# Layer-0 linear attention block: numerator and denominator from one matmul, fused normalisation with shift and scale, and a new stage order on the vector engine

A Trainium2 kernel in raw Bass, reviewed for correctness before it was run.

## The reference

~~~python
import numpy as np
import jax
import jax.numpy as jnp
def _softmax(x, axis=-1):
    return jax.nn.softmax(x, axis=axis)
def _gelu(x):
    return jax.nn.gelu(x, approximate=True)
def _silu(x):
    return jax.nn.silu(x)
def _sigmoid(x):
    return jax.nn.sigmoid(x)
def _layernorm(x, axis=-1, eps=1e-05):
    m = jnp.mean(x, axis=axis, keepdims=True)
    v = jnp.var(x, axis=axis, keepdims=True)
    return (x - m) / jnp.sqrt(v + eps)
def _scatter_add(tgt, idx, src, axis=0):
    return tgt.at[idx].add(src)
def _segment_sum(src, seg, n):
    return jax.ops.segment_sum(src, seg, n)
kernel_name = 'mk_adaln_d2_jaxref_r4_f7faf7'
def setup_inputs(seed: int=0):
    np.random.seed(seed)
    _w = jnp.asarray
    def _L0_attn_setup():
        import jax, jax.numpy as jnp
        import numpy as np
        B, T, C = (4, 1024, 256)
        H = 16
        D = C // H
        EPS = 1e-06
        def _phi(x):
            return jax.nn.elu(x) + 1.0
        key = jax.random.key(seed)
        k1, k2, k3 = jax.random.split(key, 3)
        x = jax.random.normal(k1, (B, T, C), dtype=jnp.float32)
        Wqkv = jax.random.normal(k2, (3 * C, C), dtype=jnp.float32) * (1.0 / np.sqrt(C))
        Wproj = jax.random.normal(k3, (C, C), dtype=jnp.float32) * (1.0 / np.sqrt(C))
        bproj = jnp.zeros((C,), dtype=jnp.float32)
        return {'x': x, 'Wqkv': Wqkv, 'Wproj': Wproj, 'bproj': bproj}
    _L0_attn_in = _L0_attn_setup()
    def _L0_ffn_setup():
        import jax, jax.numpy as jnp
        import numpy as np
        E, D, F = (8, 256, 1024)
        B, S = (4, 512)
        def _layernorm(x, g, b, eps=1e-05):
            mu = jnp.mean(x, axis=-1, keepdims=True)
            var = jnp.var(x, axis=-1, keepdims=True)
            return (x - mu) * jax.lax.rsqrt(var + eps) * g + b
        key = jax.random.key(seed)
        ks = jax.random.split(key, 5)
        return {'input_features': jax.random.normal(ks[0], (B, S, D), jnp.float32), 'centroids': jax.random.normal(ks[1], (E, D), jnp.float32) * 0.1, 'ln_g': jnp.ones((E, D), jnp.float32), 'ln_b': jnp.zeros((E, D), jnp.float32), 'w1': jax.random.normal(ks[2], (E, F, D), jnp.float32) * (1.0 / np.sqrt(D).astype(np.float32)), 'b1': jnp.zeros((E, F), jnp.float32), 'w2': jax.random.normal(ks[3], (E, D, F), jnp.float32) * (1.0 / np.sqrt(F).astype(np.float32)), 'b2': jnp.zeros((E, D), jnp.float32)}
    _L0_ffn_in = _L0_ffn_setup()
    _L0_c = _w((lambda *s: np.random.randn(*s).astype(np.float32) * 0.05)(8, 256))
    _L0_wmod = _w((lambda *s: np.random.randn(*s).astype(np.float32) * 0.05)(256, 6 * 256) * 256 ** (-0.5))
    def _L1_attn_setup():
        import jax, jax.numpy as jnp
        import numpy as np
        import math
        B, S, DM, H = (4, 1024, 256, 16)
        HD = DM // H
        key = jax.random.key(seed)
        ks = jax.random.split(key, 5)
        def xavier(k, shape):
            bound = math.sqrt(6.0 / (shape[0] + shape[1]))
            return jax.random.uniform(k, shape, jnp.float32, -bound, bound)
        return {'x': jax.random.normal(ks[0], (B, S, DM), jnp.float32), 'Wq': xavier(ks[1], (DM, DM)), 'Wk': xavier(ks[2], (DM, DM)), 'Wv': xavier(ks[3], (DM, DM)), 'Wfc': xavier(ks[4], (DM, DM))}
    _L1_attn_in = _L1_attn_setup()
    def _L1_ffn_setup():
        import jax, jax.numpy as jnp
        import numpy as np
        key = jax.random.key(seed)
        k0, k1, k2, k3 = jax.random.split(key, 4)
        B, S, D, F, E = (8, 512, 256, 512, 8)
        x = jax.random.normal(k0, (B, S, D), dtype=jnp.float32)
        Wg = jax.random.normal(k1, (D, E), dtype=jnp.float32) * 0.02
        W1 = jax.random.normal(k2, (E, D, F), dtype=jnp.float32) * 0.02
        W2 = jax.random.normal(k3, (E, F, D), dtype=jnp.float32) * 0.02
        return {'x': x, 'Wg': Wg, 'W1': W1, 'W2': W2}
    _L1_ffn_in = _L1_ffn_setup()
    _L1_c = _w((lambda *s: np.random.randn(*s).astype(np.float32) * 0.05)(8, 256))
    _L1_wmod = _w((lambda *s: np.random.randn(*s).astype(np.float32) * 0.05)(256, 6 * 256) * 256 ** (-0.5))
    _d = {'L0_attn_x': _L0_attn_in['x'], 'L0_attn_Wqkv': _L0_attn_in['Wqkv'], 'L0_attn_Wproj': _L0_attn_in['Wproj'], 'L0_attn_bproj': _L0_attn_in['bproj'], 'L0_ffn_centroids': _L0_ffn_in['centroids'], 'L0_ffn_ln_g': _L0_ffn_in['ln_g'], 'L0_ffn_ln_b': _L0_ffn_in['ln_b'], 'L0_ffn_w1': _L0_ffn_in['w1'], 'L0_ffn_b1': _L0_ffn_in['b1'], 'L0_ffn_w2': _L0_ffn_in['w2'], 'L0_ffn_b2': _L0_ffn_in['b2'], 'L0_c': _L0_c, 'L0_wmod': _L0_wmod, 'L1_attn_Wq': _L1_attn_in['Wq'], 'L1_attn_Wk': _L1_attn_in['Wk'], 'L1_attn_Wv': _L1_attn_in['Wv'], 'L1_attn_Wfc': _L1_attn_in['Wfc'], 'L1_ffn_Wg': _L1_ffn_in['Wg'], 'L1_ffn_W1': _L1_ffn_in['W1'], 'L1_ffn_W2': _L1_ffn_in['W2'], 'L1_c': _L1_c, 'L1_wmod': _L1_wmod}
    _x0 = _d['L0_attn_x']
    _d['L0_attn_x'] = jax.random.normal(jax.random.fold_in(jax.random.key(seed), 1), (8, 512, 256), dtype=_x0.dtype)
    del _x0
    return _d
def reference(L0_attn_x, L0_attn_Wqkv, L0_attn_Wproj, L0_attn_bproj, L0_ffn_centroids, L0_ffn_ln_g, L0_ffn_ln_b, L0_ffn_w1, L0_ffn_b1, L0_ffn_w2, L0_ffn_b2, L0_c, L0_wmod, L1_attn_Wq, L1_attn_Wk, L1_attn_Wv, L1_attn_Wfc, L1_ffn_Wg, L1_ffn_W1, L1_ffn_W2, L1_c, L1_wmod):
    def _L0_attn_ref(x, Wqkv, Wproj, bproj):
        import jax, jax.numpy as jnp
        import numpy as np
        B, T, C = (4, 1024, 256)
        H = 16
        D = C // H
        EPS = 1e-06
        def _phi(x):
            return jax.nn.elu(x) + 1.0
        b, t, c = x.shape
        qkv = jnp.einsum('btc,ec->bte', x, Wqkv)
        qkv = qkv.reshape(b, t, 3, H, D)
        q, k, v = (qkv[:, :, 0], qkv[:, :, 1], qkv[:, :, 2])
        q = _phi(q)
        k = _phi(k)
        kv = jnp.einsum('bnhd,bnhm->bhdm', k, v)
        k_sum = k.sum(axis=1)
        out = jnp.einsum('bnhd,bhdm->bnhm', q, kv)
        normalizer = jnp.einsum('bnhd,bhd->bnh', q, k_sum) + EPS
        out = out / normalizer[..., None]
        out = out.reshape(b, t, c)
        out = jnp.einsum('btc,oc->bto', out, Wproj) + bproj
        return out
    def _L0_ffn_ref(input_features, centroids, ln_g, ln_b, w1, b1, w2, b2):
        import jax, jax.numpy as jnp
        import numpy as np
        E, D, F = (8, 256, 1024)
        B, S = (4, 512)
        def _layernorm(x, g, b, eps=1e-05):
            mu = jnp.mean(x, axis=-1, keepdims=True)
            var = jnp.var(x, axis=-1, keepdims=True)
            return (x - mu) * jax.lax.rsqrt(var + eps) * g + b
        Bf, Sf, Df = input_features.shape
        x = input_features.reshape(-1, Df)
        aff = x @ centroids.T
        assign = jnp.argmax(aff, axis=1)
        order = jnp.argsort(assign)
        xs = x[order]
        es = assign[order]
        alpha = jax.nn.sigmoid(jnp.take_along_axis(aff[order], es[:, None], axis=1))
        nE = centroids.shape[0]
        y = jnp.zeros_like(xs)
        for e in range(nE):
            h = _layernorm(xs, ln_g[e], ln_b[e])
            h = jax.nn.relu(h @ w1[e].T + b1[e])
            ye = xs + h @ w2[e].T + b2[e]
            y = y + jnp.where((es == e)[:, None], ye, 0.0)
        out_sorted = alpha * y + (1.0 - alpha) * xs
        inv = jnp.argsort(order)
        return out_sorted[inv].reshape(Bf, Sf, Df)
    def _L1_attn_ref(x, Wq, Wk, Wv, Wfc):
        import jax, jax.numpy as jnp
        import numpy as np
        import math
        B, S, DM, H = (4, 1024, 256, 16)
        HD = DM // H
        b, s, dm = x.shape
        h, hd = (H, dm // H)
        Q = (x @ Wq.T).reshape(b, s, h, hd)
        K = (x @ Wk.T).reshape(b, s, h, hd)
        V = (x @ Wv.T).reshape(b, s, h, hd)
        scores = jnp.einsum('bshd,bstd->bsht', Q, K) / math.sqrt(hd)
        attn = jax.nn.softmax(scores, axis=-1)
        out = jnp.einsum('bsht,bstd->bshd', attn, V).reshape(b, s, dm)
        return out @ Wfc.T
    def _L1_ffn_ref(x, Wg, W1, W2):
        import jax, jax.numpy as jnp
        import numpy as np
        B, S, D = x.shape
        E = Wg.shape[1]
        T = B * S
        cap = max(1, T // E)
        xt = x.reshape(T, D)
        logits = xt @ Wg
        probs = jax.nn.softmax(logits, axis=-1)
        pT = probs.T
        _, top_idx = jax.lax.top_k(pT, cap)
        sel = jnp.zeros((E, T), dtype=bool).at[jnp.arange(E)[:, None], top_idx].set(True)
        masked = jnp.where(sel, pT, -jnp.inf)
        assigned = sel.any(axis=0)
        tok2exp = jnp.where(assigned, jnp.argmax(masked, axis=0), jnp.argmax(pT, axis=0))
        weights = jnp.take_along_axis(probs, tok2exp[:, None], axis=1)[:, 0]
        out = jnp.zeros_like(xt)
        for e in range(E):
            gate = jnp.where(tok2exp == e, weights, 0.0)
            h = jax.nn.gelu(xt @ W1[e], approximate=False) @ W2[e]
            out = out + gate[:, None] * h
        return out.reshape(B, S, D)
    x = L0_attn_x
    mod = (_silu(L0_c) @ L0_wmod).reshape(L0_c.shape[0], 6, 1, -1)
    sa, ca, ga, sb, cb, gb = (mod[:, 0], mod[:, 1], mod[:, 2], mod[:, 3], mod[:, 4], mod[:, 5])
    ga = (2 * (ga >= 0) - 1) * jnp.maximum(jnp.abs(ga), 0.25)
    gb = (2 * (gb >= 0) - 1) * jnp.maximum(jnp.abs(gb), 0.25)
    h = _layernorm(x, axis=-1) * (1 + ca) + sa
    x = x + ga * _L0_attn_ref(h, L0_attn_Wqkv, L0_attn_Wproj, L0_attn_bproj)
    h = _layernorm(x, axis=-1) * (1 + cb) + sb
    x = x + gb * _L0_ffn_ref(h, L0_ffn_centroids, L0_ffn_ln_g, L0_ffn_ln_b, L0_ffn_w1, L0_ffn_b1, L0_ffn_w2, L0_ffn_b2)
    mod = (_silu(L1_c) @ L1_wmod).reshape(L1_c.shape[0], 6, 1, -1)
    sa, ca, ga, sb, cb, gb = (mod[:, 0], mod[:, 1], mod[:, 2], mod[:, 3], mod[:, 4], mod[:, 5])
    ga = (2 * (ga >= 0) - 1) * jnp.maximum(jnp.abs(ga), 0.25)
    gb = (2 * (gb >= 0) - 1) * jnp.maximum(jnp.abs(gb), 0.25)
    h = _layernorm(x, axis=-1) * (1 + ca) + sa
    x = x + ga * _L1_attn_ref(h, L1_attn_Wq, L1_attn_Wk, L1_attn_Wv, L1_attn_Wfc)
    h = _layernorm(x, axis=-1) * (1 + cb) + sb
    x = x + gb * _L1_ffn_ref(h, L1_ffn_Wg, L1_ffn_W1, L1_ffn_W2)
    return x
_drawn_inputs = setup_inputs
def setup_inputs(seed=0):
    import zlib
    import numpy as np
    out = dict(_drawn_inputs(seed))
    spreads = {'L0_attn_bproj': (0.0, 0.1),
     'L0_ffn_ln_g': (1.0, 0.2),
     'L0_ffn_ln_b': (0.0, 0.536),
     'L0_ffn_b1': (0.0, 0.53),
     'L0_ffn_b2': (0.0, 0.372)}
    factors = {'L1_ffn_Wg': 8.0, 'L1_ffn_W1': 8.0, 'L1_ffn_W2': 8.0}
    for name, (base, spread) in spreads.items():
        noise = np.random.default_rng([zlib.crc32(name.encode()), seed]).standard_normal(out[name].shape)
        drawn = base * np.exp(spread * noise) if base else spread * noise
        out[name] = jnp.asarray(drawn.astype(out[name].dtype))
    for name, factor in factors.items():
        out[name] = (out[name] * factor).astype(out[name].dtype)
    return out
~~~

## The kernel before

This version passed the check below.

Parts that the change does not touch are left out, as marked.

~~~python
from contextlib import ExitStack
import numpy as np
import concourse.bass as bass
from concourse import mybir
ALU = mybir.AluOpType
ACT = mybir.ActivationFunctionType
AX = mybir.AxisListType
F32 = mybir.dt.float32
I32 = mybir.dt.int32
U32 = mybir.dt.uint32
P = 128
B, S, D = 8, 512, 256
T = B * S
NT = T // P
TB = S // P
C = D // P
H, HD = 16, 16
E = 8
F0, F1 = 1024, 512
NTILE = NT + E - 1
CAP = T // E
LN_EPS = 1e-5
ATT_EPS = 1e-6
PROB_BITS = 30
SA, CA, GA, SB_, CB, GB = range(6)
def constants():
# ... lines 27 to 31 left out
    iota_e = np.tile(np.arange(E) - E, (P, 1))
    restart = np.tile((np.arange(E * NT) % NT != 0), (P, 1))
    tile_no = np.tile(np.arange(NTILE + 1), (P, 1))
# ... lines 35 to 38 left out
N_CONST = 4 * P + E + E * NT + NTILE + 1
def two_layer_kernel(nc, a, dbg=None):
    ctx = ExitStack()
    with ctx:
        def sbuf(name, cols, dt=F32):
            return ctx.enter_context(nc.sbuf_tensor(name, [P, cols], dt))
        def sem(name):
            return ctx.enter_context(nc.semaphore(name))
# ... lines 47 to 65 left out
        psall = ctx.enter_context(nc.psum_tensor("psall", [P, 8 * 512], F32))
# ... lines 67 to 84 left out
        mod_d = nc.dram_tensor("mod_rows", [B, 2 * 6 * D], F32).ap()
        slots_in = nc.dram_tensor("slots_in", [NTILE * P, D], F32).ap()
        slots_out = nc.dram_tensor("slots_out", [NTILE * P, D], F32).ap()
# ... lines 88 to 106 left out
        def settle(eng):
            eng.nop(nofuse=True)
        def bc_mid(ap, n):
            return ap.unsqueeze(1).broadcast_to([ap.shape[0], n, ap.shape[1]])
        def bc_last(ap, n):
            return ap.unsqueeze(2).broadcast_to([ap.shape[0], ap.shape[1], n])
        cv = Carve(whi)
# ... lines 114 to 122 left out
        with nc.Block() as block:
            @block.sync
            def _(eng):
# ... lines 126 to 129 left out
                eng.wait_ge(s_z, 1)
                eng.dma_start(slots_in.rearrange("(j p) d -> p j d", p=P), bc_mid(zeros, NTILE)).then_inc(s_zero, 16)
                eng.dma_start(wlo[:, :], a["w1"]).then_inc(s_w1, 16)
                eng.wait_ge(s_mr, 1)
# ... lines 134 to 141 left out
            def _(eng):
# ... lines 143 to 155 left out
                for part in (CA, CB):
                    ch.put(eng.tensor_scalar(mr3[0:B, :, part, :], mr3[0:B, :, part, :], 1.0, None, ALU.add))
                    ch.put(eng.tensor_scalar(modT4[:, :, 2 * part:2 * part + 2, :],
                                             modT4[:, :, 2 * part:2 * part + 2, :], 1.0, None, ALU.add))
                ga3, gs3 = (g[0:B, :].rearrange("p (l d) -> p l d", l=2) for g in (g_abs, g_sgn))
                for part in (GA, GB):
                    g = mr3[0:B, :, part, :]
                    ch.put(eng.tensor_scalar(gs3, g, 0.0, 2.0, ALU.is_ge, ALU.mult))
                    ch.do(eng.scalar_tensor_tensor(ga3, g, -1.0, g, ALU.mult, ALU.max))
                    ch.do(eng.tensor_scalar(ga3, ga3, 0.25, None, ALU.max))
                    ch.do(eng.scalar_tensor_tensor(g, gs3, -1.0, ga3, ALU.add, ALU.mult))
                eng.memset(small[:, 0:1], 0.0).then_inc(s_mr, 1)
            @block.tensor
            def _(eng):
                eng.wait_ge(s_sc, 1)
                c4 = cT.rearrange("p (l c b) -> p l c b", l=2, c=C)
                for l in range(2):
                    for n in range(3):
                        for c in range(C):
                            eng.matmul(ps[3 * l + n][0:B, :], c4[:, l, c, :], wmod[:, l, c, n * 512:(n + 1) * 512],
                                       start=c == 0, stop=c == C - 1)
                    for j in range(12):
                        for c in range(C):
                            last = eng.matmul(ps[6][:, (l * 12 + j) * B:(l * 12 + j + 1) * B],
                                              wmod[:, l, c, j * P:(j + 1) * P], c4[:, l, c, :],
                                              start=c == 0, stop=c == C - 1)
                last.then_inc(s_mm, 1)
        cv = Carve(whi)
        modbc = cv(B * 4 * D).rearrange("p (b j d) -> p b j d", b=B, d=D)
        wqkv = cv(C * 3 * D).rearrange("p (c n) -> p c n", c=C)
        wproj = cv(C * D).rearrange("p (c n) -> p c n", c=C)
        cent = proj_bias[:, D:D + C * E].rearrange("p (c e) -> p c e", c=C)
        bproj = proj_bias[:, 0:D]
        hT = cv(C * S).rearrange("p (c n) -> p c n", c=C)
        n3 = cv(TB * D).rearrange("p (k d) -> p k d", d=D)
        fq = cv(C * S)
        fq3 = fq.rearrange("p (c n) -> p c n", c=C)
        fk = cv(TB * D)
        fk3 = fk.rearrange("p (k d) -> p k d", d=D)
        h3 = cv(TB * D).rearrange("p (k d) -> p k d", d=D)
        oT = cv(C * S).rearrange("p (c n) -> p c n", c=C)
        kvm = [extra[:, c * P:(c + 1) * P] for c in range(C)]
        ksm = [extra[:, 2 * P + c * P // HD:2 * P + (c + 1) * P // HD] for c in range(C)]
        den_sb = extra[:, 3 * P:3 * P + TB * H]
        head_of = blocks.rearrange("p (h d) -> p h d", d=HD)[:, :, 0]
        PH = P // HD
        b_num, b_den = psall[:, 4 * 512:6 * 512], ps[6][:, 0:TB * C * PH]
        stat_sets = [(st[:, :], mv[:, :], rstd[:, :])] + [(small[:, o:o + 6 * TB], small[:, o + 6 * TB:o + 8 * TB], small[:, o + 8 * TB:o + 9 * TB])
                                        for o in (0, 9 * TB)]
        mod_rows4 = mod_d.rearrange("b (l j d) -> b l j d", l=2, d=D)
        def load_modbc(eng, parts):
            for n, (l, j) in enumerate(parts):
                eng.dma_start(modbc[:, :, n, :],
                              mod_rows4[:, l, j, :].unsqueeze(0).broadcast_to([P, B, D])).then_inc(s_modbc, 16)
        names = "mv1 rs1 n nT hT q eq phiq kv ek phik kvo kvm att o oT oTc pr pa mv2 rs2 h mv3 rs3 n2 hTT hTc aff key gh gx"
        ev = {n: sem("a_" + n) for n in names.split()}
        def run(eng, stages, ch=None, per=0):
            def step(s):
                for lag, stage in stages:
                    if not isinstance(s, int) or 0 <= s - lag < B:
                        stage(s - lag)
            step(0)
            step(1)
            with eng.Fori(2, B) as s:
                if ch:
                    ch.loop(s - 2, per)
                step(s)
                if ch:
                    ch.end(B - 2)
            step(B)
            step(B + 1)
        def wait_prev(eng, s, b, per=1):
            if not (isinstance(b, int) and b == 0):
                eng.wait_ge(s, b * per)
        with nc.Block() as block:
            @block.sync
            def _(eng):
                eng.dma_start(wqkv, a["wqkv0"]).then_inc(s_wa, 16)
                eng.dma_start(wproj, a["wproj0"]).then_inc(s_wa, 16)
                eng.dma_start(cent, a["cent"]).then_inc(s_wa, 16)
                eng.dma_start(bproj, a["bproj"].partition_broadcast(P)).then_inc(s_wa, 16)
                load_modbc(eng, [(0, GA), (0, CB), (0, SB_), (0, GB)])
                eng.wait_ge(s_wa, 64)
                eng.wait_ge(s_modbc, 64)
            @block.vector
            def _(eng):
                ch = Chain(eng, "s_va")
                eng.wait_ge(s_x, 16)
                eng.wait_ge(s_cst, 16)
                def xk(b):
                    return [x3[:, bass.ds(b * TB + k, 1), :].rearrange("p o d -> p (o d)") for k in range(TB)]
                def mb(b, j):
                    return modbc[:, bass.ds(b, 1), j, :].broadcast_to([P, TB, D])
                def then(b, name, ins):
                    ins.then_inc(ev[name], 1)
                    eng.wait_ge(ev[name], b + 1)
                def moments(b, which, tiles):
                    st_, mv_, _ = stat_sets[which - 1]
                    settle(eng)
                    for k, ap in enumerate(tiles):
                        last = eng.bn_stats(st_[:, 6 * k:6 * k + 6], ap)
                    ch.do(last)
                    settle(eng)
                    for k in range(TB):
                        last = eng.bn_aggr(mv_[:, 2 * k:2 * k + 2], st_[:, 6 * k:6 * k + 6])
                    last.then_inc(ev[f"mv{which}"], 1)
                def normalize(b, which, outs, ins):
                    _, mv_, rs_ = stat_sets[which - 1]
                    eng.wait_ge(ev[f"rs{which}"], b + 1)
                    for k, (o, i) in enumerate(zip(outs, ins)):
                        last = eng.tensor_scalar(o, i, mv_[:, 2 * k:2 * k + 1], rs_[:, k:k + 1], ALU.subtract, ALU.mult)
                    return last
                def stats_x(b):
                    wait_prev(eng, ev["n"], b)
                    moments(b, 1, xk(b))
                def norm_x(b):
                    wait_prev(eng, ev["nT"], b)
                    normalize(b, 1, [n3[:, k, :] for k in range(TB)], xk(b)).then_inc(ev["n"], 1)
                def phi_q(b):
                    eng.wait_ge(ev["eq"], b + 1)
                    ch.do(eng.tensor_scalar(fq, fq, 1.0, None, ALU.min))
                    for c in range(C):
                        last = eng.scalar_tensor_tensor(fq3[:, c, :], ps[2 + c][:, :], 0.0, fq3[:, c, :], ALU.max, ALU.add)
                    last.then_inc(ev["phiq"], 1)
                def phi_k(b):
                    for k in range(TB):
                        eng.wait_ge(ev["ek"], b * TB + (k + 1))
                        ch.do(eng.tensor_scalar(fk3[:, k, :], fk3[:, k, :], 1.0, None, ALU.min))
                        eng.scalar_tensor_tensor(fk3[:, k, :], ps[k % 2][:, 0:D], 0.0, fk3[:, k, :], ALU.max, ALU.add).then_inc(ev["phik"], 1)
                def mask_kv(b):
                    eng.wait_ge(ev["kvo"], b + 1)
                    wait_prev(eng, ev["att"], b)
                    for c in range(C):
                        eng.tensor_tensor(kvm[c], ps[2 + c][:, 0:P], blocks, ALU.mult)
                        last = eng.tensor_scalar(ksm[c], head_of, ps[2 + c][:, P:P + 1], None, ALU.mult)
                    last.then_inc(ev["kvm"], 1)
                def divide(b):
                    eng.wait_ge(ev["att"], b + 1)
                    ch.do(eng.tensor_scalar(den_sb, b_den, ATT_EPS, None, ALU.add))
                    ch.do(eng.reciprocal(den_sb, den_sb))
                    eng.tensor_tensor(fk.rearrange("p (h d) -> p h d", d=HD), b_num.rearrange("p (h d) -> p h d", d=HD),
                                      bc_last(den_sb, HD), ALU.mult).then_inc(ev["o"], 1)
                def add_attention(b):
                    eng.wait_ge(ev["pr"], b + 1)
                    wait_prev(eng, ev["gx"], b)
                    wait_prev(eng, ev["hTT"], b)
                    then(b, "pa", eng.tensor_tensor(h3, b_num.rearrange("p (k d) -> p k d", d=D), bc_mid(bproj, TB), ALU.add))
                    ch.do(eng.tensor_tensor(h3, h3, mb(b, 0), ALU.mult))
                    xb = x3[:, bass.ds(b * TB, TB), :]
                    ch.do(eng.tensor_tensor(xb, xb, h3, ALU.add))
                    moments(b, 2, xk(b))
                def norm_h(b):
                    ch.do(normalize(b, 2, [h3[:, k, :] for k in range(TB)], xk(b)))
                    ch.do(eng.tensor_tensor(h3, h3, mb(b, 1), ALU.mult))
                    then(b, "h", eng.tensor_tensor(h3, h3, mb(b, 2), ALU.add))
                    moments(b, 3, [h3[:, k, :] for k in range(TB)])
                def norm_rows(b):
                    normalize(b, 3, [rows3[:, bass.ds(b * TB + k, 1), :].rearrange("p o d -> p (o d)") for k in range(TB)],
                              [h3[:, k, :] for k in range(TB)]).then_inc(ev["n2"], 1)
                def keep_scores(b):
                    eng.wait_ge(ev["aff"], b + 1)
                    settle(eng)
                    eng.tensor_copy(key3[:, bass.ds(b * TB, TB), :].rearrange("p k e -> p (k e)"), ps[4][:, 0:TB * E]).then_inc(ev["key"], 1)
                eng.wait_ge(s_wa, 64)
                eng.wait_ge(s_modbc, 64)
                run(eng, [(2, divide), (1, phi_q), (0, stats_x), (2, add_attention), (1, phi_k), (2, norm_h), (1, mask_kv),
                          (0, norm_x), (2, norm_rows), (2, keep_scores)], ch, 14)
            @block.gpsimd
            def _(eng):
                eng.wait_ge(s_modbc, 64)
                def add_h(b):
                    eng.wait_ge(ev["n2"], b + 1)
                    eng.wait_ge(ev["hTT"], b + 1)
                    eng.tensor_tensor(h3, h3, modbc[:, bass.ds(b, 1), 3, :].broadcast_to([P, TB, D]), ALU.mult).then_inc(ev["gh"], 1)
                    eng.wait_ge(ev["gh"], b + 1)
                    xb = x3[:, bass.ds(b * TB, TB), :]
                    eng.tensor_tensor(xb, xb, h3, ALU.add).then_inc(ev["gx"], 1)
                run(eng, [(2, add_h)])
            @block.scalar
            def _(eng):
                eng.preload_act_table_set("natural_log_exp_and_others")
                s_ln = [sem(f"a_ln{i}") for i in range(3)]
                def rstd_of(which):
                    _, mv_, rs_ = stat_sets[which - 1]
                    def stage(b):
                        eng.wait_ge(ev[f"mv{which}"], b + 1)
                        var = mv_.rearrange("p (k s) -> p k s", s=2)[:, :, 1]
                        eng.activation(rs_, var, ACT.Ln, bias=eps_t[:, :]).then_inc(s_ln[which - 1], 1)
                        eng.wait_ge(s_ln[which - 1], b + 1)
                        eng.activation(rs_, rs_, ACT.Exp, scale=-0.5).then_inc(ev[f"rs{which}"], 1)
                    return stage
                def shift_h(b):
                    eng.wait_ge(ev["nT"], b + 1)
                    wait_prev(eng, ev["kv"], b, TB)
# ... lines 350 to 354 left out
                def exp_q(b):
                    eng.wait_ge(ev["q"], b + 1)
                    wait_prev(eng, ev["att"], b)
                    for c in range(C):
                        last = eng.activation(fq3[:, c, :], ps[2 + c][:, :], ACT.Exp)
                    last.then_inc(ev["eq"], 1)
                def keep_kv(tiles):
                    def stage(b):
                        for k in tiles:
                            eng.wait_ge(ev["kv"], b * TB + (k + 1))
                            if k == 0:
                                wait_prev(eng, ev["kvo"], b)
                                wait_prev(eng, ev["oT"], b)
                            eng.activation(vs4[:, k, :, 0:P], ps[k % 2][:, D:2 * D].rearrange("p (c n) -> p c n", c=C), ACT.Copy)
                            eng.activation(fk3[:, k, :], ps[k % 2][:, 0:D], ACT.Exp).then_inc(ev["ek"], 1)
                    return stage
                def copy_oT(b):
                    eng.wait_ge(ev["oT"], b + 1)
                    wait_prev(eng, ev["aff"], b)
                    for c in range(C):
                        last = eng.activation(oT[:, c, :], ps[6 + c][:, :], ACT.Copy)
                    last.then_inc(ev["oTc"], 1)
                def copy_hT(b):
                    eng.wait_ge(ev["hTT"], b + 1)
                    for c in range(C):
                        last = eng.activation(oT[:, c, :], ps[6 + c][:, :], ACT.Copy)
                    last.then_inc(ev["hTc"], 1)
                run(eng, [(1, shift_h), (2, copy_oT), (1, exp_q), (0, rstd_of(1)), (1, keep_kv((0, 1))), (2, rstd_of(2)),
                          (1, keep_kv((2, 3))), (2, rstd_of(3)), (2, copy_hT)])
            @block.tensor
            def _(eng):
                eng.wait_ge(s_cst, 16)
                eng.wait_ge(s_wa, 64)
                def attend(b):
                    eng.wait_ge(ev["kvm"], b + 1)
                    eng.wait_ge(ev["phiq"], b + 1)
                    wait_prev(eng, ev["key"], b)
                    wait_prev(eng, ev["hTc"], b)
                    for k in range(TB):
                        for c in range(C):
                            q = fq3[:, c, k * P:(k + 1) * P]
                            eng.matmul(b_num[:, (k * C + c) * P:(k * C + c + 1) * P], q, kvm[c], start=True, stop=True)
                            last = eng.matmul(b_den[:, (k * C + c) * PH:(k * C + c + 1) * PH], q, ksm[c], start=True, stop=True)
                    last.then_inc(ev["att"], 1)
                def turn(src, at, ready, done, freed):
                    def stage(b):
                        eng.wait_ge(ev[ready], b + 1)
                        freed(b)
                        for k in range(TB):
                            for c in range(C):
                                last = eng.transpose(ps[at + c][:, k * P:(k + 1) * P], src[:, k, c * P:(c + 1) * P], ident)
                        last.then_inc(ev[done], 1)
                    return stage
                turn_n = turn(n3, 0, "n", "nT", lambda b: wait_prev(eng, ev["phik"], b, TB))
                turn_o = turn(fk3, 6, "o", "oT", lambda b: None)
                turn_h = turn(h3, 6, "h", "hTT", lambda b: eng.wait_ge(ev["oTc"], b + 1))
                def q_proj(b):
                    eng.wait_ge(ev["hT"], b + 1)
                    wait_prev(eng, ev["kvm"], b)
                    for j in range(C):
                        for c in range(C):
                            last = eng.matmul(ps[2 + j][:, :], wqkv[:, c, j * P:(j + 1) * P], hT[:, c, :], start=c == 0, stop=c == C - 1)
                    last.then_inc(ev["q"], 1)
                def kv_proj(b):
                    for k in range(TB):
                        if k >= 2:
                            eng.wait_ge(ev["phik"], b * TB + (k - 1))
                        for c in range(C):
                            last = eng.matmul(ps[k % 2][:, :], hT[:, c, k * P:(k + 1) * P], wqkv[:, c, D:3 * D], start=c == 0, stop=c == C - 1)
                        last.then_inc(ev["kv"], 1)
                def kv_sum(b):
                    eng.wait_ge(ev["phiq"], b + 1)
                    eng.wait_ge(ev["phik"], b * TB + TB)
                    for c in range(C):
                        for k in range(TB):
                            last = eng.matmul(ps[2 + c][:, 0:P + 1], fk3[:, k, c * P:(c + 1) * P], vs4[:, k, c, :], start=k == 0, stop=k == TB - 1)
                    last.then_inc(ev["kvo"], 1)
                def project(b):
                    eng.wait_ge(ev["oTc"], b + 1)
                    for k in range(TB):
                        for c in range(C):
                            last = eng.matmul(b_num[:, k * D:(k + 1) * D], oT[:, c, k * P:(k + 1) * P], wproj[:, c, :],
                                              start=c == 0, stop=c == C - 1)
                    last.then_inc(ev["pr"], 1)
                def score(b):
                    eng.wait_ge(ev["hTc"], b + 1)
                    eng.wait_ge(ev["pa"], b + 1)
                    for k in range(TB):
                        for c in range(C):
                            last = eng.matmul(ps[4][:, k * E:(k + 1) * E], oT[:, c, k * P:(k + 1) * P], cent[:, c, :], start=c == 0, stop=c == C - 1)
                    last.then_inc(ev["aff"], 1)
                run(eng, [(2, attend), (1, turn_n), (2, turn_o), (1, q_proj), (2, project), (1, kv_proj), (1, kv_sum),
                          (2, turn_h), (2, score)])
        cv = Carve(whi)
        onehot, eqx, rank, tt, incl, tmp = (cv(NT * E) for _ in range(6))
        gtx, thr_b, sel = (cv(NT * E) for _ in range(3))
        mx, amin, anyt = cv(NT), cv(NT), cv(NT)
        cnt_i, tiles_f, tiles_incl = cv(E, I32), cv(E), cv(E)
        bit, thr, cand, add_i = (cv(E, I32) for _ in range(4))
        part, ngt = cv(E), cv(E)
        texp_f = cv(NTILE + 1)
        cmp = cv((NTILE + 1) * E)
        def te(ap):
            return ap.rearrange("p (t e) -> p t e", e=E)
        def et_as_te(ap):
            return ap.rearrange("p (e t) -> p t e", e=E)
        def prefix_pe(eng, src):
            eng.matmul(ps[0][:, 0:NT * E], before, src, start=True, stop=True)
            return eng.matmul(ps[1][:, 0:NT * E], ones, src, start=True, stop=True)
        def prefix_dve(eng, ch):
            ch.do(eng.tensor_copy(tt.rearrange("p (e t) -> p e t", e=E), ps[1][:, 0:NT * E].rearrange("p (t e) -> p e t", e=E)))
            ch.do(eng.tensor_tensor_scan(incl, restart, tt, 0.0, ALU.mult, ALU.add))
            ch.do(eng.tensor_tensor(tt, incl, tt, ALU.subtract))
            ch.do(eng.tensor_tensor(te(rank), te(ps[0][:, 0:NT * E]), et_as_te(tt), ALU.add))
        def choose(eng, ch):
            ch.do(eng.tensor_reduce(mx, key3, AX.X, ALU.max))
            ch.do(eng.tensor_tensor(te(eqx), key3, bc_last(mx, E), ALU.is_ge))
            ch.do(eng.tensor_tensor(te(eqx), te(eqx), bc_mid(iota_e, NT), ALU.mult))
            ch.do(eng.tensor_reduce(amin, te(eqx), AX.X, ALU.min))
            return eng.tensor_tensor(te(onehot), bc_mid(iota_e, NT), bc_last(amin, E), ALU.is_equal)
        def place(eng, ch):
            prefix_dve(eng, ch)
            total = incl.rearrange("p (e t) -> p e t", e=E)[:, :, NT - 1]
            ch.do(eng.tensor_scalar(cnt_i, total, float(P - 1), None, ALU.add))
            ch.do(eng.tensor_scalar(cnt_i, cnt_i, 7, None, ALU.arith_shift_right))
            ch.do(eng.tensor_copy(tiles_f, cnt_i))
            ch.do(eng.tensor_tensor_scan(tiles_incl, ones[:, 0:E], tiles_f, 0.0, ALU.mult, ALU.add))
            ch.do(eng.tensor_tensor(tiles_f, tiles_incl, tiles_f, ALU.subtract))
            ch.do(eng.tensor_scalar(tiles_f, tiles_f, float(P), None, ALU.mult))
            ch.do(eng.tensor_tensor(te(rank), te(rank), bc_mid(tiles_f, NT), ALU.add))
            ch.do(eng.tensor_tensor(rank, rank, onehot, ALU.mult))
            ch.do(eng.tensor_reduce(amin, te(rank), AX.X, ALU.add))
# ... lines 487 to 651 left out
        def waits0(eng, who):
            if who == "sync":
# ... lines 654 to 656 left out
                eng.dma_start(b1T, a["b1T"]).then_inc(s_bias, 16)
                eng.dma_start(b2bc, a["b2"].unsqueeze(0).broadcast_to([P, E, D])).then_inc(s_bias, 16)
            else:
                eng.wait_ge(s_bias, 64)
# ... lines 661 to 677 left out
        GR = P // 8
# ... lines 679 to 703 left out
        qk_d = [nc.dram_tensor(f"qk_turn{i}", [4 * P, P], F32).ap() for i in range(2)]
        v_d = nc.dram_tensor("v_turn", [NT, P, D], F32).ap()
        o_d = [nc.dram_tensor(f"o_turn{i}", [P, D], F32).ap() for i in range(2)]
# ... lines 707 to 736 left out
        with nc.Block() as block:
            @block.sync
            def _(eng):
# ... lines 740 to 749 left out
                def load_qk(t):
                    eng.wait_ge(s_qst, t.t * 32 + 32)
                    settle(eng)
                    t.wait(eng, c_["ss"], -2)
                    eng.dma_start(qk16[t.par][0:HD], qk_d[t.par].rearrange("(n d) t -> d n t", d=HD)).then_inc(s_qld, 16)
                def load_v(t):
                    if t.after(2):
# ... lines 757 to 762 left out
                def store_o(t):
                    eng.wait_ge(c_["oc"], t.t + 1)
                    eng.dma_start(o_d[t.par].rearrange("(g t) (h d) -> (t h) g d", g=GR, d=HD), oc).then_inc(s_ost, 16)
                def load_o(t):
                    eng.wait_ge(s_ost, t.t * 16 + 16)
# ... lines 768 to 772 left out
            def _(eng):
                eng.memset(vp[0][:, :, HD:HD + 1], 1.0)
                eng.memset(vp[1][:, :, HD:HD + 1], 1.0).then_inc(s_vone, 1)
                eng.memset(ebd[0], 0.0)
                eng.memset(ebd[1], 0.0).then_inc(s_ebz, 1)
# ... lines 778 to 786 left out
                def mask_scores(t):
                    eng.wait_ge(c_["comp"], t.t + 1)
                    s3 = sc[t.par]
                    eng.tensor_tensor(s3, s3, bc_mid(mask, GR), ALU.add).then_inc(c_["msk"], 1)
                token_pipeline(eng, [(5, mask_scores), (0, gather)])
            @block.vector
            def _(eng):
                ch = {}
                eng.wait_ge(s_modbc, 128)
                s_d = {n: sem("cd_" + n) for n in "t1 x1 b1 t2 x2 b2 n2a n2b mx rc".split()}
                def then(t, name, ins):
                    ins.then_inc(s_d[name], 1)
                    eng.wait_ge(s_d[name], t.t + 1)
                def xt(t):
                    return x3[:, bass.ds(t.t, 1), :].rearrange("p o d -> p (o d)")
                def mb(t, j):
                    return modbc[:, bass.ds(t.b, 1), j, :].rearrange("p o d -> p (o d)")
                def moments(t, ln, names, done):
# ... lines 805 to 808 left out
                def add_experts(t):
                    eng.wait_ge(s_gat[t.par], t.pairs * 16 + 16)
                    then(t, "t1", eng.scalar_tensor_tensor(tmp1, fin[t.par], weight[:, bass.ds(t.t, 1)], mb(t, 0), ALU.mult, ALU.mult))
                    eng.tensor_tensor(xt(t), xt(t), tmp1, ALU.add).then_inc(c_["f"], 1)
                    eng.wait_ge(c_["f"], t.t + 1)
                    moments(t, ln1[t.par], "b1", "mv1")
                def add_attention(t):
                    eng.wait_ge(c_["pr"], t.t + 1)
                    eng.tensor_tensor(tmp2, b_pr, mb(t, 1), ALU.mult).then_inc(c_["pa"], 1)
                    eng.wait_ge(c_["pa"], t.t + 1)
                    then(t, "x2", eng.tensor_tensor(xt(t), xt(t), tmp2, ALU.add))
                    moments(t, ln2[t.par], "b2", "mv2")
                def norm1(t):
                    eng.wait_ge(c_["rs1"], t.t + 1)
                    if t.after(1):
                        eng.wait_ge(c_["nT"], t.t)
                    eng.tensor_scalar(n1, xt(t), ln1[t.par][1][:, 0:1], ln1[t.par][2], ALU.subtract, ALU.mult).then_inc(c_["n"], 1)
                def norm2(t):
                    eng.wait_ge(c_["rs2"], t.t + 1)
                    if t.after(1):
                        eng.wait_ge(c_["h1r"], t.t)
                        eng.wait_ge(c_["tH"], t.t)
                    then(t, "n2a", eng.tensor_scalar(h1s, xt(t), ln2[t.par][1][:, 0:1], ln2[t.par][2], ALU.subtract, ALU.mult))
                    then(t, "n2b", eng.tensor_tensor(h1s, h1s, mb(t, 2), ALU.mult))
                    eng.tensor_tensor(h1s, h1s, mb(t, 3), ALU.add).then_inc(c_["h"], 1)
                def keep_logits(t):
                    eng.wait_ge(c_["lg"], t.t + 1)
                    settle(eng)
                    eng.tensor_copy(key3[:, bass.ds(t.t, 1), :].rearrange("p o e -> p (o e)"), b_lg).then_inc(c_["key"], 1)
                def sub_max(t):
                    s3 = sc[t.par]
                    eng.wait_ge(c_["msk"], t.t + 1)
                    then(t, "mx", eng.tensor_reduce(mx1, s3, AX.X, ALU.max))
                    eng.tensor_tensor(s3, s3, bc_last(mx1, 32), ALU.subtract).then_inc(c_["sub"], 1)
                def turn_exp(t):
                    eng.wait_ge(c_["ex"], t.t + 1)
# ... lines 845 to 851 left out
                    last.then_inc(c_["et"], 1)
                def divide(t):
                    eng.wait_ge(c_["pv"], t.t + 1)
                    if t.after(1):
                        eng.wait_ge(s_ost, t.t * 16)
                    then(t, "rc", eng.reciprocal(rs1, b_pv[:, :, HD]))
                    eng.tensor_tensor(oc, b_pv[:, :, 0:HD], bc_last(rs1, HD), ALU.mult).then_inc(c_["oc"], 1)
                token_pipeline(eng, [(2, norm1), (11, norm2), (8, divide), (10, add_attention), (6, turn_exp),
                                     (11, keep_logits), (5, sub_max), (1, add_experts)])
            @block.scalar
            def _(eng):
# ... lines 863 to 882 left out
                def copy_oT(t):
                    eng.wait_ge(c_["tO"], t.t + 1)
                    if t.after(1):
                        eng.wait_ge(c_["pr"], t.t)
                    eng.activation(oTk, b_turn[:, D:2 * D], ACT.Copy).then_inc(c_["oT"], 1)
                def compact(t):
                    eng.wait_ge(c_["ss"], t.t + 1)
# ... lines 890 to 894 left out
                def order_q(t):
                    eng.wait_ge(s_qld, t.t * 16 + 16)
                    t.wait(eng, c_["ss"], -2)
                    eng.activation(qg[t.par][0:HD], qk16[t.par][0:HD, 0:H, :].rearrange("p h t -> p t h"), ACT.Copy).then_inc(c_["qo"], 1)
                def keep_qkv(t):
                    eng.wait_ge(c_["qkv"], t.t + 1)
# ... lines 901 to 912 left out
                def exps(t):
                    eng.wait_ge(c_["sub"], t.t + 1)
                    eng.activation(sc[t.par], sc[t.par], ACT.Exp, scale=HD ** -0.5).then_inc(c_["ex"], 1)
                token_pipeline(eng, [(2, shift_h), (5, compact), (11, keep_h), (3, order_q), (2, keep_qkv), (9, copy_oT),
                                     (1, rstd1), (10, rstd2), (5, exps)])
            @block.tensor
            def _(eng):
# ... lines 920 to 936 left out
                def turn_n(t):
                    eng.wait_ge(c_["n"], t.t + 1)
                    t.wait(eng, c_["oT"], -8)
                    for c in range(C):
                        last = eng.transpose(b_turn[:, c * P:(c + 1) * P], n1[:, c * P:(c + 1) * P], ident)
# ... lines 942 to 948 left out
                def qkv(t):
                    eng.wait_ge(c_["hT"], t.t + 1)
                    if t.after(1):
                        eng.wait_ge(c_["qke"], t.t)
                    t.wait(eng, c_["pa"], -8)
                    for m in range(4):
                        for c in range(C):
# ... lines 956 to 959 left out
                def turn_h(t):
                    eng.wait_ge(c_["h"], t.t + 1)
                    t.wait(eng, c_["hT"], 9)
                    t.wait(eng, c_["oT"], 1)
                    t.wait(eng, c_["h1T"], -1)
                    for c in range(C):
                        last = eng.transpose(b_turn[:, c * P:(c + 1) * P], h1s[:, c * P:(c + 1) * P], ident)
                    last.then_inc(c_["tH"], 1)
                def project(t):
                    eng.wait_ge(c_["oT"], t.t + 1)
                    t.wait(eng, c_["pa"], -1)
                    t.wait(eng, c_["qke"], 7)
                    for c in range(C):
# ... lines 973 to 985 left out
        with nc.Block() as block:
# ... lines 987 to 991 left out
            def _(eng):
                ch = Chain(eng, "s_vq")
                ch.do(eng.tensor_reduce(mx, key3, AX.X, ALU.max))
                eng.tensor_tensor(key3, key3, bc_last(mx, E), ALU.subtract).then_inc(q_sub, 1)
                eng.wait_ge(q_exp, 1)
                ch.do(eng.tensor_reduce(mx, key3, AX.X, ALU.add))
# ... lines 998 to 1014 left out
                eng.tensor_reduce(part, te(gtx).rearrange("p t e -> p e t"), AX.X, ALU.add).then_inc(q_gt, 1)
                eng.tensor_tensor(te(sel), key3, bc_mid(thr_f, NT), ALU.is_equal).then_inc(q_eq, 1)
                eng.wait_ge(q_pe, 1)
                ch.do(eng.tensor_scalar(ngt, ps[2][:, 0:E], -1.0, float(CAP), ALU.mult, ALU.add))
# ... lines 1019 to 1040 left out
            def _(eng):
                with eng.Fori(0, PROB_BITS) as i:
                    eng.wait_ge(q_part, i + 1)
                    eng.matmul(ps[0][:, 0:E], ones, part, start=True, stop=True).then_inc(q_cnt, 1)
                eng.wait_ge(q_gt, 1)
                eng.matmul(ps[2][:, 0:E], ones, part, start=True, stop=True)
# ... lines 1047 to 1070 left out
        with nc.Block() as block:
            @block.sync
            def _(eng):
                eng.dma_start(gb1, mod_rows4[:, 1, GB, :].unsqueeze(0).broadcast_to([P, B, D])).then_inc(z_gb, 16)
                out_b = a["out"].rearrange("(b k p) d -> b p k d", k=TB, p=P)
                with eng.Fori(0, B) as b:
# ... lines 1077 to 1092 left out
            def _(eng):
# ... lines 1094 to 1096 left out
                with eng.Fori(0, B) as b:
                    ch.loop(b, TB)
                    for k in range(TB):
                        xk = x3[:, bass.ds(b * TB + k, 1), :].rearrange("p o d -> p (o d)")
                        eng.wait_ge(z_gat[k], b * 16 + 16)
                        ch.do(eng.scalar_tensor_tensor(fr[k], fr[k], weight[:, bass.ds(b * TB + k, 1)],
                                                       gb1[:, bass.ds(b, 1), :].rearrange("p o d -> p (o d)"), ALU.mult, ALU.mult))
                        eng.tensor_tensor(xk, xk, fr[k], ALU.add).then_inc(z_f, 1)
                    ch.end(B)
def kernel(L0_attn_x, L0_attn_Wqkv, L0_attn_Wproj, L0_attn_bproj, L0_ffn_centroids, L0_ffn_ln_g, L0_ffn_ln_b,
# ... lines 1107 to 1140 left out
    for name, arr in arrays.items():
        arr = np.ascontiguousarray(arr)
        feed["in_" + name] = arr
        aps[name] = nc.dram_tensor("in_" + name, arr.shape, mybir.dt.from_np(arr.dtype), kind="ExternalInput").ap()
    aps["out"] = nc.dram_tensor("out", [T, D], F32, kind="ExternalOutput").ap()
# ... lines 1146 to 1149 left out
~~~

## The change

The masked key-value matrix and the masked key sum now sit side by side in one 136-column operand, so `attend` issues one matmul per tile and channel half instead of two, with each token tile in its own PSUM bank. `norm_h` folds the second layer norm and its modulation into two `scalar_tensor_tensor` passes per tile. The second-moment statistics become their own stage, `stats_sum`. The vector engine's stages are reordered so that `phi_k` runs in two halves around `stats_sum`, matching the two `keep_kv` halves on the scalar engine.

~~~diff
--- before.py
+++ after.py
@@ -193,14 +193,15 @@
         fk = cv(TB * D)
         fk3 = fk.rearrange("p (k d) -> p k d", d=D)
         h3 = cv(TB * D).rearrange("p (k d) -> p k d", d=D)
         oT = cv(C * S).rearrange("p (c n) -> p c n", c=C)
-        kvm = [extra[:, c * P:(c + 1) * P] for c in range(C)]
-        ksm = [extra[:, 2 * P + c * P // HD:2 * P + (c + 1) * P // HD] for c in range(C)]
+        PH = P // HD
+        PW = P + PH
+        kvm = [extra[:, c * PW:(c + 1) * PW] for c in range(C)]
         den_sb = extra[:, 3 * P:3 * P + TB * H]
         head_of = blocks.rearrange("p (h d) -> p h d", d=HD)[:, :, 0]
-        PH = P // HD
-        b_num, b_den = psall[:, 4 * 512:6 * 512], ps[6][:, 0:TB * C * PH]
+        b_att = psall[:, 4 * 512:8 * 512].rearrange("p (k n) -> p k n", k=TB)[:, :, 0:C * PW]
+        b_pr = psall[:, 4 * 512:6 * 512]
         stat_sets = [(st[:, :], mv[:, :], rstd[:, :])] + [(small[:, o:o + 6 * TB], small[:, o + 6 * TB:o + 8 * TB], small[:, o + 8 * TB:o + 9 * TB])
                                         for o in (0, 9 * TB)]
         mod_rows4 = mod_d.rearrange("b (l j d) -> b l j d", l=2, d=D)
         def load_modbc(eng, parts):
@@ -276,39 +277,53 @@
                     ch.do(eng.tensor_scalar(fq, fq, 1.0, None, ALU.min))
                     for c in range(C):
                         last = eng.scalar_tensor_tensor(fq3[:, c, :], ps[2 + c][:, :], 0.0, fq3[:, c, :], ALU.max, ALU.add)
                     last.then_inc(ev["phiq"], 1)
-                def phi_k(b):
-                    for k in range(TB):
+                def phi_k(b, tiles):
+                    for k in tiles:
                         eng.wait_ge(ev["ek"], b * TB + (k + 1))
                         ch.do(eng.tensor_scalar(fk3[:, k, :], fk3[:, k, :], 1.0, None, ALU.min))
                         eng.scalar_tensor_tensor(fk3[:, k, :], ps[k % 2][:, 0:D], 0.0, fk3[:, k, :], ALU.max, ALU.add).then_inc(ev["phik"], 1)
                 def mask_kv(b):
                     eng.wait_ge(ev["kvo"], b + 1)
                     wait_prev(eng, ev["att"], b)
                     for c in range(C):
-                        eng.tensor_tensor(kvm[c], ps[2 + c][:, 0:P], blocks, ALU.mult)
-                        last = eng.tensor_scalar(ksm[c], head_of, ps[2 + c][:, P:P + 1], None, ALU.mult)
+                        eng.tensor_tensor(kvm[c][:, 0:P], ps[2 + c][:, 0:P], blocks, ALU.mult)
+                        last = eng.tensor_scalar(kvm[c][:, P:PW], head_of, ps[2 + c][:, P:P + 1], None, ALU.mult)
                     last.then_inc(ev["kvm"], 1)
                 def divide(b):
                     eng.wait_ge(ev["att"], b + 1)
-                    ch.do(eng.tensor_scalar(den_sb, b_den, ATT_EPS, None, ALU.add))
+                    att = b_att.rearrange("p k (c n) -> p c k n", c=C)
+                    dens = den_sb.rearrange("p (k c h) -> p c k h", k=TB, c=C)
+                    out = fk.rearrange("p (k c h d) -> p c k h d", k=TB, c=C, d=HD)
+                    for c in range(C):
+                        last = eng.tensor_scalar(dens[:, c], att[:, c, :, P:PW], ATT_EPS, None, ALU.add)
+                    ch.do(last)
                     ch.do(eng.reciprocal(den_sb, den_sb))
-                    eng.tensor_tensor(fk.rearrange("p (h d) -> p h d", d=HD), b_num.rearrange("p (h d) -> p h d", d=HD),
-                                      bc_last(den_sb, HD), ALU.mult).then_inc(ev["o"], 1)
+                    for c in range(C):
+                        last = eng.tensor_tensor(out[:, c], att[:, c, :, 0:P].rearrange("p k (h d) -> p k h d", d=HD),
+                                                 dens[:, c].unsqueeze(3).broadcast_to([P, TB, PH, HD]), ALU.mult)
+                    last.then_inc(ev["o"], 1)
                 def add_attention(b):
                     eng.wait_ge(ev["pr"], b + 1)
                     wait_prev(eng, ev["gx"], b)
                     wait_prev(eng, ev["hTT"], b)
-                    then(b, "pa", eng.tensor_tensor(h3, b_num.rearrange("p (k d) -> p k d", d=D), bc_mid(bproj, TB), ALU.add))
+                    then(b, "pa", eng.tensor_tensor(h3, b_pr.rearrange("p (k d) -> p k d", d=D), bc_mid(bproj, TB), ALU.add))
                     ch.do(eng.tensor_tensor(h3, h3, mb(b, 0), ALU.mult))
                     xb = x3[:, bass.ds(b * TB, TB), :]
                     ch.do(eng.tensor_tensor(xb, xb, h3, ALU.add))
+                def stats_sum(b):
                     moments(b, 2, xk(b))
                 def norm_h(b):
-                    ch.do(normalize(b, 2, [h3[:, k, :] for k in range(TB)], xk(b)))
-                    ch.do(eng.tensor_tensor(h3, h3, mb(b, 1), ALU.mult))
-                    then(b, "h", eng.tensor_tensor(h3, h3, mb(b, 2), ALU.add))
+                    _, mv_, rs_ = stat_sets[1]
+                    c1, s1 = (modbc[:, bass.ds(b, 1), j, :].rearrange("p o d -> p (o d)") for j in (1, 2))
+                    eng.wait_ge(ev["rs2"], b + 1)
+                    for k, xt in enumerate(xk(b)):
+                        last = eng.scalar_tensor_tensor(h3[:, k, :], xt, mv_[:, 2 * k:2 * k + 1], c1, ALU.subtract, ALU.mult)
+                    ch.do(last)
+                    for k in range(TB):
+                        last = eng.scalar_tensor_tensor(h3[:, k, :], h3[:, k, :], rs_[:, k:k + 1], s1, ALU.mult, ALU.add)
+                    then(b, "h", last)
                     moments(b, 3, [h3[:, k, :] for k in range(TB)])
                 def norm_rows(b):
                     normalize(b, 3, [rows3[:, bass.ds(b * TB + k, 1), :].rearrange("p o d -> p (o d)") for k in range(TB)],
                               [h3[:, k, :] for k in range(TB)]).then_inc(ev["n2"], 1)
@@ -317,10 +332,11 @@
                     settle(eng)
                     eng.tensor_copy(key3[:, bass.ds(b * TB, TB), :].rearrange("p k e -> p (k e)"), ps[4][:, 0:TB * E]).then_inc(ev["key"], 1)
                 eng.wait_ge(s_wa, 64)
                 eng.wait_ge(s_modbc, 64)
-                run(eng, [(2, divide), (1, phi_q), (0, stats_x), (2, add_attention), (1, phi_k), (2, norm_h), (1, mask_kv),
-                          (0, norm_x), (2, norm_rows), (2, keep_scores)], ch, 14)
+                run(eng, [(2, divide), (1, phi_q), (2, add_attention), (1, lambda b: phi_k(b, (0, 1))), (2, stats_sum),
+                          (1, lambda b: phi_k(b, (2, 3))), (0, stats_x), (2, norm_h), (1, mask_kv), (0, norm_x),
+                          (2, norm_rows), (2, keep_scores)], ch, 13)
             @block.gpsimd
             def _(eng):
                 eng.wait_ge(s_modbc, 64)
                 def add_h(b):
@@ -391,11 +407,9 @@
                     wait_prev(eng, ev["key"], b)
                     wait_prev(eng, ev["hTc"], b)
                     for k in range(TB):
                         for c in range(C):
-                            q = fq3[:, c, k * P:(k + 1) * P]
-                            eng.matmul(b_num[:, (k * C + c) * P:(k * C + c + 1) * P], q, kvm[c], start=True, stop=True)
-                            last = eng.matmul(b_den[:, (k * C + c) * PH:(k * C + c + 1) * PH], q, ksm[c], start=True, stop=True)
+                            last = eng.matmul(b_att[:, k, c * PW:(c + 1) * PW], fq3[:, c, k * P:(k + 1) * P], kvm[c], start=True, stop=True)
                     last.then_inc(ev["att"], 1)
                 def turn(src, at, ready, done, freed):
                     def stage(b):
                         eng.wait_ge(ev[ready], b + 1)
@@ -432,9 +446,9 @@
                 def project(b):
                     eng.wait_ge(ev["oTc"], b + 1)
                     for k in range(TB):
                         for c in range(C):
-                            last = eng.matmul(b_num[:, k * D:(k + 1) * D], oT[:, c, k * P:(k + 1) * P], wproj[:, c, :],
+                            last = eng.matmul(b_pr[:, k * D:(k + 1) * D], oT[:, c, k * P:(k + 1) * P], wproj[:, c, :],
                                               start=c == 0, stop=c == C - 1)
                     last.then_inc(ev["pr"], 1)
                 def score(b):
                     eng.wait_ge(ev["hTc"], b + 1)
~~~

## The check

The check is the build for the chip, then a run in the instruction-level simulator with its race detector on. The run must end, and the outputs must be finite and agree with the reference within bounds. The ways it can end:

A. it passes
B. a data race: two accesses to the same memory (SBUF, PSUM or DRAM) that nothing orders, a PSUM bank conflict among them
C. a semaphore race: a wait that different increments can meet, or an increment or clear that is not ordered with a wait and can change what the wait sees
D. deadlock or hang: instructions wait on each other for ever, whether the build finds the cycle, the simulator stops, or the run times out
E. NaN or inf turns up in an output or on the way
F. wrong values: finite, but they differ from the reference by more than the check allows
G. a read of memory that was never written or still holds another tile's data, or an access out of bounds
H. the build refuses the kernel: no space, an operand or instruction that the hardware rules do not allow, or a check of the builder such as low-precision accumulation
I. the chip stops the program with an error

## The review, before the run

**Least trusted place: the new vector order against the unchanged scalar order.** `run` emits stages in list order, and each engine executes them in that order.

- Vector at step s: divide(s-2), phi_q(s-1), add_attention(s-2), phi_k tiles 0,1 (s-1), stats_sum(s-2), phi_k tiles 2,3 (s-1), then `(0, stats_x)`.
- Scalar at step s, not touched by the diff: shift_h(s-1), copy_oT(s-2), exp_q(s-1), `(0, rstd_of(1))`, `(1, keep_kv((0, 1)))`, and so on.

Step 0 runs stats_x(0), rstd1(0) and norm_x(0), leaving `mv1` = 1, `rs1` = 1 and `n` = 1.

Step 1, engine by engine:
- PE: turn_n(0) and q_proj(0) run. kv_proj(0) does k=0 and k=1, so `kv` = 2. At k=2 it stops on `eng.wait_ge(ev["phik"], b * TB + (k - 1))`, which needs `phik` ≥ 1.
- Scalar: shift_h(0) and exp_q(0) run. rstd_of(1) with b=1 then stops on `eng.wait_ge(ev[f"mv{which}"], b + 1)`, which needs `mv1` ≥ 2.
- Vector: phi_q(0) runs. phi_k(0) with k=0 stops on `eng.wait_ge(ev["ek"], b * TB + (k + 1))`, which needs `ek` ≥ 1.

`ek` is raised only by keep_kv(0), which sits behind rstd1(1) on the scalar engine. `mv1` reaches 2 only through stats_x(1), which sits behind both halves of phi_k(0) on the vector engine. Each waits for the other, and no other engine raises either semaphore.

The old order had `(0, stats_x)` before `(1, phi_k)`, so `mv1` was already 2. The cycle closes in the unrolled `step(1)`, before the `Fori`. The `stats_sum` placement does agree with `rstd_of(2)` between the two `keep_kv` halves; only the first layer norm's statistics are out of step.

**Checked and sound:**
- Chain count: divide 2, phi_q 1, add_attention 2, phi_k 4, stats_sum 1, stats_x 1, norm_h 2. The total is 13, equal to the argument of `run`.
- `extra`: kvm takes columns 0 to 271 and `den_sb` starts at 384, so they do not overlap.
- `b_att`: tile k is in bank 4+k and uses 272 of 512 columns, so no matmul crosses a bank.
- Accumulate flags: two `start=True, stop=True` groups share a bank. By the Trainium skill's PSUM page, `first_mm` clears bits and not data, and nothing accumulates later, so c=0 survives c=1.
- Banks 6 and 7: attend waits for the previous `hTc`, which covers the last reader. turn_o waits for `o`, which follows divide's reads.
- Banks 4 and 5: attend waits for the previous `key`, which follows `aff` and `pa`. project waits for `oTc`, which follows `o`.
- kvm reuse: mask_kv waits for the previous `att`; attend waits for `kvm`.
- divide: `dens[:, c]` is [P,4,8], and the output and both inputs are [P,4,8,16]. That is three free dimensions, with only one tensor input from PSUM. The column order (k c h d) matches the old `fk` layout.
- Same-engine ordering: signalling only the last of several writes is the pattern `moments` already used.
- norm_h: (x − mean)·c1, then ·rstd + s1, equals the old three steps up to rounding. `c1` and `s1` are slots 1 and 2 (CB, SB_), as before.
- add_attention still waits for the previous `gx` and `hTT` before it writes `h3`.

The remaining doubt is whether the builder accepts the broadcast operand in divide; nothing seen forbids it.

A 2, B 2, C 1, D 91, E 0, F 1, G 1, H 2, I 0

Forecast: D

## The result

The version deadlocked.

~~~text
DeadlockException: Deadlock detected!
simulate(): machine quiescent with 39 timeline(s) still parked — deadlock:
  core 0 I-1160: parked on SemWait { wait: SyncWait { sync_type: semaphore, id: 97, ant_name: Some("barrier_Pool_Activation_PE_DVE_SP_release"), wait_mode: sem_ge_imm, wait_value: Some(1), wait_reg: None }, receive_overhead_ns: 0 }
  core 0 I-225: parked on SemWait { wait: SyncWait { sync_type: semaphore, id: 127, ant_name: Some("a_ek"), wait_mode: sem_ge_imm, wait_value: Some(1), wait_reg: None }, receive_overhead_ns: 7 }
  core 0 I-227: parked on DeviceAcquire { device: Engine { engine: DVE, component: WAIT_STAGE }, role: OTHER, parts: DeviceParts { mask: 65535, mode: 0 } }
  core 0 I-229: parked on DeviceAcquire { device: Engine { engine: DVE, component: WAIT_STAGE }, role: OTHER, parts: DeviceParts { mask: 65535, mode: 0 } }
  core 0 I-231: parked on DeviceAcquire { device: Engine { engine: DVE, component: WAIT_STAGE }, role: OTHER, parts: DeviceParts { mask: 65535, mode: 0 } }
  core 0 I-233: parked on DeviceAcquire { device: Engine { engine: DVE, component: WAIT_STAGE }, role: OTHER, parts: DeviceParts { mask: 65535, mode: 0 } }
  core 0 I-235: parked on DeviceAcquire { device: Engine { engine: DVE, component: WAIT_STAGE }, role: OTHER, parts: DeviceParts { mask: 65535, mode: 0 } }
  core 0 I-237: parked on DeviceAcquire { device: Engine { engine: DVE, component: WAIT_STAGE }, role: OTHER, parts: DeviceParts { mask: 65535, mode: 0 } }
  core 0 I-239: parked on DeviceAcquire { device: Engine { engine: DVE, component: WAIT_STAGE }, role: OTHER, parts: DeviceParts { mask: 65535, mode: 0 } }
  core 0 I-241: parked on DeviceAcquire { device: Engine { engine: DVE, component: WAIT_STAGE }, role: OTHER, parts: DeviceParts { mask: 65535, mode: 0 } }
  core 0 I-667: parked on SemWait { wait: SyncWait { sync_type: semaphore, id: 142, ant_name: Some("a_n2"), wait_mode: sem_ge_reg, wait_value: None, wait_reg: Some("Pool_tmp_664") }, receive_overhead_ns: 8 }
  core 0 I-716: parked on SemWait { wait: SyncWait { sync_type: semaphore, id: 118, ant_name: Some("a_mv1"), wait_mode: sem_ge_imm, wait_value: Some(2), wait_reg: None }, receive_overhead_ns: 8 }
  core 0 I-718: parked on DeviceAcquire { device: Engine { engine: Activation, component: WAIT_STAGE }, role: OTHER, parts: DeviceParts { mask: 65535, mode: 0 } }
  core 0 I-720: parked on DeviceAcquire { device: Engine { engine: Activation, component: WAIT_STAGE }, role: OTHER, parts: DeviceParts { mask: 65535, mode: 0 } }
[cut]
~~~

## The repair

A later version passed the same check. Against the failing version:

~~~diff
--- before.py
+++ after.py
@@ -389,20 +389,20 @@
                     wait_prev(eng, ev["aff"], b)
                     for c in range(C):
                         last = eng.activation(oT[:, c, :], ps[6 + c][:, :], ACT.Copy)
                     last.then_inc(ev["oTc"], 1)
                 def copy_hT(b):
                     eng.wait_ge(ev["hTT"], b + 1)
                     for c in range(C):
                         last = eng.activation(oT[:, c, :], ps[6 + c][:, :], ACT.Copy)
                     last.then_inc(ev["hTc"], 1)
-                run(eng, [(1, shift_h), (2, copy_oT), (1, exp_q), (0, rstd_of(1)), (1, keep_kv((0, 1))), (2, rstd_of(2)),
-                          (1, keep_kv((2, 3))), (2, rstd_of(3)), (2, copy_hT)])
+                run(eng, [(1, shift_h), (2, copy_oT), (1, exp_q), (1, keep_kv((0, 1))), (2, rstd_of(2)),
+                          (1, keep_kv((2, 3))), (0, rstd_of(1)), (2, rstd_of(3)), (2, copy_hT)])
             @block.tensor
             def _(eng):
                 eng.wait_ge(s_cst, 16)
                 eng.wait_ge(s_wa, 64)
                 def attend(b):
                     eng.wait_ge(ev["kvm"], b + 1)
                     eng.wait_ge(ev["phiq"], b + 1)
                     wait_prev(eng, ev["key"], b)
                     wait_prev(eng, ev["hTc"], b)
~~~

## Why

**The fault.** Two engines run matching stages in opposite orders. `run` emits each engine's stages in list order, and each engine executes them in that order.

The change moved `(0, stats_x)` on the vector engine. It used to stand before `(1, phi_k)`. It now stands after both halves:

`(1, lambda b: phi_k(b, (0, 1))), (2, stats_sum), (1, lambda b: phi_k(b, (2, 3))), (0, stats_x)`

The scalar list was left as it was, with `(0, rstd_of(1)), (1, keep_kv((0, 1)))`. The statistics are therefore wanted before `keep_kv` on one engine and produced after `phi_k` on the other.

**Order of events.** Step 0 runs only the lag-0 stages. stats_x(0) raises `mv1` to 1, and rstd1(0) and norm_x(0) follow. In the unrolled `step(1)`, lag-1 stages have b = 0 and lag-0 stages have b = 1.

- Vector, in code order: phi_q(0), phi_k(0) tiles 0 and 1, phi_k(0) tiles 2 and 3, then stats_x(1). The first phi_k wait is `eng.wait_ge(ev["ek"], b * TB + (k + 1))`, that is 0·4 + 1 = 1.
- Scalar, in code order: shift_h(0), exp_q(0), rstd1(1), then keep_kv(0). The wait in rstd1(1) is `eng.wait_ge(ev[f"mv{which}"], b + 1)`, that is 2.

The vector engine waits at phi_k(0) for `ek`. Only keep_kv raises it, and keep_kv(0) stands behind the scalar engine's rstd1(1). The scalar engine waits there for `mv1` to reach 2. Only stats_x(1) can do that, and it stands behind phi_k(0) on the vector engine. The cycle is complete with these two engines.

**The message.** It shows both waits with these values: I-225 on `a_ek` with `wait_value: Some(1)`, and I-716 on `a_mv1` with `wait_value: Some(2)`. Both are immediate waits, as the unrolled steps produce.

The entries parked on the DVE and Activation `WAIT_STAGE` are instructions queued on those two engines. The wait on `a_n2` is the gpsimd `add_h`, which needs `norm_rows`, a later vector stage. The barrier release at I-1160 is one more waiter, since the stuck engines cannot leave the block. These are consequences.

**The repair.** It moves one entry of the scalar list. `(0, rstd_of(1))` now follows `(1, keep_kv((2, 3)))`. In step 1 the scalar engine then runs keep_kv(0) for tiles 0 and 1 first, so `ek` rises and phi_k runs. `phik` then lets `kv_proj` go past its wait at k = 2. keep_kv for tiles 2 and 3 and the second phi_k half follow. stats_x(1) raises `mv1` to 2, and rstd1(1) finds it.

Later stages agree too. stats_sum and `rstd_of(2)` both lie between the halves. `rstd_of(1)` still precedes `rstd_of(3)`, as stats_x precedes norm_h.

This is a cure, because the cycle is gone from the instruction order. No wait or count was loosened. The merged `attend` matmul, `b_att`, the two-pass `norm_h` and the count 13 are untouched by the repair, and the repaired version passed with them. They have no part in the fault.

Moving `(0, stats_x)` back before the first phi_k half should also break this cycle (not run).

**Not settled.** The list is cut, so the tensor engine's own wait is not seen. By the code it stands at `kv_proj` k = 2, waiting for `phik`. The cycle does not need it.

## On a chip

It would hang on a chip as well, since the cycle lies in the program order of two engines and their semaphore waits, not in a rule of the checker. This rests on the code and on the Trainium skill's page Debugging Trainium Hangs, which names an unsatisfiable set of semaphore waits as a cause of hangs; no chip run is shown.

## The review in hindsight

The review was right, in both letter and cause. The deciding step was to write the stage lists of two engines side by side, the changed one and the unchanged one. It then put numbers on `step(1)`: "rstd_of(1) with b=1 then stops" needing `mv1` ≥ 2, and phi_k(0) stopping on `ek` ≥ 1. The run reports both of these waits with these values, among others.

It also checked that "no other engine raises either semaphore", which turns a suspicious order into a proven cycle. It separated the harmful move, `stats_x`, from the harmless one, `stats_sum`, by comparing each with its `rstd_of` partner. The repair, which touches only the place of `rstd_of(1)`, bears that out.

The items it listed as sound were all left as they were by the repair, and that version passed.

## What to carry to other kernels

When stages are reordered on one in-order engine, write its list beside the lists of the engines it exchanges semaphores with, including those the diff does not touch. For each pair of handshakes between two engines, check that the producer's order on one side agrees with the consumer's order on the other. Work the first step in which both stages are live with real semaphore values. Here that was an unrolled step before the loop, and two waits with their values, together with the place of each semaphore's raiser in the other engine's list, showed the cycle.
